# A change to a kernel

A Trainium2 kernel in raw Bass. Each change is traced through the code before it is run; then its result is given, and at the end why.

## The inputs

From the reference program:

~~~python
kernel_name = 'mk_seq_preln_d1_jaxref_r8_21dd88'
~~~

The reference program's inputs, by name, type and shape:

~~~text
L0_attn_h_t: float32 [8, 1024, 128]
L0_attn_W_DQ: float32 [128, 32]
L0_attn_b_DQ: float32 [32]
L0_attn_W_UQ: float32 [32, 1024]
L0_attn_b_UQ: float32 [1024]
L0_attn_W_DKV: float32 [128, 32]
L0_attn_b_DKV: float32 [32]
L0_attn_W_UK: float32 [32, 1024]
L0_attn_b_UK: float32 [1024]
L0_attn_W_UV: float32 [32, 1024]
L0_attn_b_UV: float32 [1024]
L0_attn_W_QR: float32 [32, 256]
L0_attn_b_QR: float32 [256]
L0_attn_W_KR: float32 [128, 32]
L0_attn_b_KR: float32 [32]
L0_attn_W_O: float32 [1024, 128]
L0_attn_b_O: float32 [128]
L0_ffn_w_gate: float32 [352, 128]
L0_ffn_w_up: float32 [352, 128]
L0_ffn_w_down: float32 [128, 352]
~~~

## The kernel

This version passes the check below. Parts that the changes do not touch are left out, as marked.

~~~python
from contextlib import ExitStack
import concourse.bass as bass
from concourse import mybir
F32 = mybir.dt.float32
F32R = mybir.dt.float32r
BF16 = mybir.dt.bfloat16
F16 = mybir.dt.float16
U32 = mybir.dt.uint32
ALU = mybir.AluOpType
ACT = mybir.ActivationFunctionType
AX = mybir.AxisListType
P = 128
# ... lines 13 to 19 left out
class Chain:
    def __init__(self, sem, per_pass):
# ... lines 22 to 27 stand in the diff
    def wait(self):
        if self.n:
            self.eng.wait_ge(self.sem, self.base + self.n)
    def link(self, ins):
        self.mark(ins)
        self.wait()
    def end(self):
        assert self.n == self.per_pass, (self.n, self.per_pass)
def mla_fp4_ffn_kernel(nc, x, W_DQ, b_DQ, W_UQ, b_UQ, W_DKV, b_DKV, W_UK, b_UK, W_UV, b_UV,
                       W_QR, b_QR, W_KR, b_KR, W_O, b_O, w_gate, w_up, w_down, out):
    B, S, D = x.shape
    DC = W_DQ.shape[1]
    DR = W_KR.shape[1]
    H = W_QR.shape[1] // DR
    DK = W_UQ.shape[1] // H
    I = w_gate.shape[0]
    LAT = DC + DR
    NT = S // P
# ... lines 46 to 53 left out
    IK = [(k, min(P, I - k)) for k in range(0, I, P)]
    NIK = len(IK)
    NB_H = I // FP4_BLOCK
# ... lines 57 to 60 left out
    with ExitStack() as ctx:
# ... lines 62 to 65 left out
        def sem(name):
            return ctx.enter_context(nc.semaphore(name))
        scores_ps = [bank(f"scores_ps{i}") for i in range(2)]
        rowmax_ps = [bank(f"rowmax_ps{i}") for i in range(2)]
        values_ps = [bank(f"values_ps{i}") for i in range(2)]
# ... lines 71 to 77 stand in the diff
        minus_half = sb("minus_half", [P, NT])
        wd = sb("wd", [P, 2 * LAT])
# ... lines 80 to 90 left out
        wdown_raw = sb("wdown_raw", [P, I])
# ... lines 92 to 100 left out
        wgu_t = sb("wgu_t", [P, 2, I])
        wdown_t = sb("wdown_t", [P, NIK, D])
        x_in = sb("x_in", [P, NT, D])
        stats = sb("stats", [P, NT, 6])
# ... lines 105 to 120 left out
        row_max = sb("row_max", [P, NT])
# ... lines 122 to 138 left out
        xq_t = sb("xq_t", [P, P])
        tanh_g = sb("tanh_g", [P, I])
        gated = sb("gated", [P, I])
        hidden = sb("hidden", [P, I])
        hq = sb("hq", [P, I])
# ... lines 144 to 146 left out
        quant_h = [sb(f"quant_h{i}", [P, n]) for i, n in enumerate((NB_H,) * 3 + (I, I))]
        x_loaded, w_loaded = sem("x_loaded"), sem("w_loaded")
        res_loaded = [sem(f"res_loaded{i}") for i in range(2)]
        out_stored = [sem(f"out_stored{i}") for i in range(2)]
        consts_ready, ident_zeroed, bias_low_moved = sem("consts_ready"), sem("ident_zeroed"), sem("bias_low_moved")
        setup_pe, setup_act, absorb_low, absorb_ready = sem("setup_pe"), sem("setup_act"), sem("absorb_low"), sem("absorb_ready")
        chain_s = Chain(sem("chain_s"), 9 * (2 * NIK + 1))
        var_ready, rstd_ready, xn_ready = sem("var_ready"), sem("rstd_ready"), sem("xn_ready")
        xn_transposed, xn_t_ready = sem("xn_transposed"), sem("xn_t_ready")
# ... lines 156 to 162 stand in the diff
        shift_ready, shift_loaded = sem("shift_ready"), sem("shift_loaded")
        scores_ready, prob_ready, prob_lo_ready = sem("scores_ready"), sem("prob_ready"), sem("prob_lo_ready")
        prob_used = [sem(f"prob_used{i}") for i in range(NRING)]
        values_used = [sem(f"values_used{i}") for i in range(2)]
        chain_h = Chain(sem("chain_h"), 2)
        ctx_transposed, ctx_t_ready = sem("ctx_transposed"), sem("ctx_t_ready")
# ... lines 169 to 178 stand in the diff
        class Quantizer:
            def __init__(self, chain, temps, src, dst):
# ... lines 181 to 188 left out
            def largest(self):
                self.chain.wait()
                self.chain.mark(nc.vector.tensor_reduce(self.max, self.src, AX.X, ALU.max, apply_absolute_value=True))
            def scales(self):
                self.chain.wait()
                self.chain.mark(nc.vector.tensor_scalar(self.scale, self.max, 1.0 / FP4_MAX, FP4_MIN_SCALE, ALU.mult, ALU.max))
            def invert(self):
                self.chain.wait()
                self.chain.mark(nc.vector.reciprocal(self.inv, self.scale))
            def divide(self):
                self.chain.wait()
                self.chain.mark(nc.vector.tensor_tensor(self.blocks(self.a), self.src, self.spread(self.inv), ALU.mult))
            def exponents(self):
                self.chain.wait()
                self.chain.mark(nc.vector.tensor_scalar(self.b.bitcast(U32), self.a.bitcast(U32), EXPONENT_BITS, None,
                                                        ALU.bitwise_and))
            def steps(self):
                self.chain.wait()
                self.chain.mark(nc.vector.tensor_scalar(self.b, self.b, 1.0, ROUND_HALF, ALU.max, ALU.mult))
            def add(self):
                self.chain.wait()
                self.chain.mark(nc.vector.scalar_tensor_tensor(out=self.a, in0=self.a, scalar=TIES_DOWN, in1=self.b,
                                                               op0=ALU.mult, op1=ALU.add))
            def subtract(self):
                self.chain.wait()
                self.chain.mark(nc.vector.tensor_tensor(self.a, self.a, self.b, ALU.subtract))
            def store(self):
                self.chain.wait()
                return nc.vector.tensor_tensor(self.dst, self.blocks(self.a), self.spread(self.scale), ALU.mult)
        def tile_of(b, h, stage):
            back = stage - 1
            bb, j = (b - 1, h - back) if h >= back else (b - 2, h - back + NT)
            return bb, j, b * H + h - NT - back
        def in_stage(b, h, stage):
            return not isinstance(b, int) or b * H + h - NT - (stage - 1) >= 0
# ... lines 224 to 233 left out
        def _(sp):
            count = [0]
            def load(dst, src):
                sp.dma_start(dst, src).then_inc(w_loaded, 16)
# ... lines 238 to 242 left out
            sp.dma_start(x_in[:, :, :], x[0].rearrange("(j p) d -> p j d", p=P)).then_inc(x_loaded, 16)
# ... lines 244 to 267 left out
            sp.dma_start(bo_row[:, :], row(b_O)).then_inc(out_stored[0], 16)
            sp.dma_start(bdkv_row[:, :], row(b_DKV)).then_inc(out_stored[1], 16)
            sp.wait_ge(absorb_low, 1)
            sp.dma_start(absorb[QK - 1:QK, :, 0, :].bitcast(F32), absorb_l[QK - 1:QK, :, :].bitcast(F32)).then_inc(bias_low_moved, 16)
            sp.dma_start(absorb[QK - 1:QK, :, 1, :].bitcast(F32), absorb_l[QK - 1:QK, :, :].bitcast(F32)).then_inc(bias_low_moved, 16)
            def load_x(b):
                sp.wait_ge(xn_ready, 2 * b)
                sp.dma_start(x_in[:, :, :], x[bass.ds(b, 1), :, :].rearrange("a (j p) d -> p (a j) d", p=P))\
                  .then_inc(x_loaded, 16)
            def load_shift(n, h):
                sp.wait_ge(shift_ready, 2 * (n + 1))
                for k, part in enumerate((shift_hi, shift_lo)):
                    sp.dma_start(q_lo[h % NQ][LAT + k:LAT + k + 1, :].bitcast(F32).rearrange("a (j s) -> a j s", s=P),
                                 part[:, :].bitcast(F32)).then_inc(shift_loaded, 16)
            def load_residual(b, j, i):
                sp.dma_start(x_res[:, j % 2, :], x[bass.ds(b, 1), j * P:(j + 1) * P, :].rearrange("a p d -> (a p) d"))\
                  .then_inc(res_loaded[j % 2], 16)
            def store(b, j, i):
                sp.wait_ge(y_ready, i + 1)
                sp.dma_start(out[bass.ds(b, 1), j * P:(j + 1) * P, :].rearrange("a p d -> (a p) d"), y[:, j % 2, :])\
                  .then_inc(out_stored[j % 2], 16)
            def batch(b, par):
                last = isinstance(b, int) and b == B - 1
                for h in range(H):
                    if in_stage(b, h, 1):
                        load_residual(*tile_of(b, h, 1))
                    if in_stage(b, h, 3):
                        store(*tile_of(b, h, 3))
                    if h == 3 and not (isinstance(b, int) and b + 2 >= B):
                        load_x(b + 2)
                    if not (last and h == H - 1):
                        load_shift(b * H + h + 1, (h + 1) % H)
            load_x(1)
            load_shift(0, 0)
            all_batches(sp, batch)
            for k in range(NT + 2):
                n = B * NT + k
                if k < NT:
                    if k >= 2:
                        sp.wait_ge(x2_ready, n - NT - 1)
                    load_residual(B - 1, k, n - NT)
                store((n - NT - 2) // NT, (n - NT - 2) % NT, n - NT - 2)
            for r in range(2):
                sp.wait_ge(out_stored[r], 16 * (B * NT // 2 + 1))
        @block.gpsimd
        def _(pool):
            pool.memset(ident[:, :], 0.0).then_inc(ident_zeroed, 1)
            pool.wait_ge(ident_zeroed, 1)
            pool.affine_select(out=ident[:, :], in_=ident[:, :], compare_op=ALU.not_equal, fill=1.0, base=0,
# ... lines 317 to 323 left out
            def batch(b, par):
                last = isinstance(b, int) and b == B - 1
                for h in range(H):
                    n = b * H + h
                    for u in range(NSTEP):
                        r = u % NRING
# ... lines 330 to 338 stand in the diff
            all_batches(pool, batch)
            for j in range(NT):
                inverse_std2((B - 1) * NT + j)
        @block.scalar
        def _(act):
# ... lines 344 to 346 left out
            for h in range(H):
                act.wait_ge(setup_pe, 2 * h + 1)
                for r in range(3):
                    nc.scalar.copy(head_t[:, r * DC:(r + 1) * DC], miscA[:, 0:DC])
                for r in range(2):
                    nc.scalar.copy(head_t[:, W3 + r:W3 + r + 1], miscA[:, DC:DC + 1])
                nc.scalar.copy(head_t[:, QK:QK + 2 * DC + 1], miscA[:, DC + 1:3 * DC + 2]).then_inc(setup_act, 1)
                act.wait_ge(setup_pe, 2 * h + 2)
                nc.scalar.mul(absorb_f[:, h, 0:DC], miscB[0:QK, 0:DC], SCALE).then_inc(setup_act, 1)
                at = h * DC % P
                nc.scalar.copy(wvo[at:at + DC, h * DC // P, :], miscB[0:DC, P:2 * P]).then_inc(setup_act, 1)
# ... lines 358 to 381 left out
            def copy_context_t(i, src):
                act.wait_ge(ctx_transposed, i + 1)
                nc.scalar.copy(context_t[:, :], src[:, 0:H * DC]).then_inc(ctx_t_ready, 1)
            def copy_xq_t(i, src):
# ... lines 386 to 392 stand in the diff
                full, m = (NIK - 1) * P, IK[-1][1]
                nc.scalar.copy(hq_t[:, 0:full], src[:, 0:full]).then_inc(hq_t_ready, 1)
                nc.scalar.copy(hq_t[0:m, full:full + P], src[0:m, full:full + P]).then_inc(hq_t_ready, 1)
            def batch(b, par):
                last = isinstance(b, int) and b == B - 1
                for h in range(H):
# ... lines 399 to 401 left out
                    for u in range(NSTEP):
# ... lines 403 to 407 left out
                            q_high(n + 2, h + 2, 1)
                        if u == 2 and in_stage(b, h, 1):
# ... lines 410 to 416 stand in the diff
                                if h == 3:
                                    keys_high(b + 1, nxt, half, misc[half])
                                if h == 4:
# ... lines 420 to 427 stand in the diff
                copy_xn_t(0, half, misc[half])
            for half in range(2):
# ... lines 430 to 436 left out
            nc.scalar.copy(wgu_t[:, 0, :], miscA[:, 0:I]).then_inc(setup_act, 1)
            nc.scalar.copy(wgu_t[:, 1, :], miscB[:, 0:I]).then_inc(setup_act, 1)
            act.wait_ge(setup_pe, 2 * H + 3)
            for t, (k, m) in enumerate(IK):
# ... lines 441 to 454 stand in the diff
                nc.vector.memset(row_sum_inv[:, half, :], 1.0).then_inc(values_used[half], 1)
            nc.vector.memset(ones_row[:, :], 1.0).then_inc(consts_ready, 1)
            nc.vector.memset(minus_half[:, :], -0.5).then_inc(consts_ready, 1)
            for r in range(2):
# ... lines 459 to 470 stand in the diff
                chain_ln.link(nc.vector.tensor_tensor(squares, stats[:, :, 2], stats[:, :, 5], ALU.add))
                nc.vector.tensor_scalar(mean[:, :], total, 0.5, None, ALU.mult)
                nc.vector.tensor_scalar(var, squares, 1.0 / D, LN_EPS, ALU.mult, ALU.add)
                chain_ln.link(nc.vector.scalar_tensor_tensor(out=between, in0=diff, scalar=0.25, in1=diff,
                                                             op0=ALU.mult, op1=ALU.mult))
                nc.vector.tensor_tensor(var_eps[:, :], var, between, ALU.add).then_inc(var_ready, 1)
                chain_ln.end()
            def normalize_x(b, half):
                dve.wait_ge(rstd_ready, b + 1)
                for j in range(half * NT // 2, (half + 1) * NT // 2):
                    ins = nc.vector.tensor_scalar(xn[:, j, :], x_in[:, j, :], mean[:, j:j + 1], rstd[:, j:j + 1],
                                                  ALU.subtract, ALU.mult)
                ins.then_inc(xn_ready, 1)
            def keys_low(b, par, half, src):
                dve.wait_ge(k_hi_ready, 6 * b + 3 * half + 3)
                nc.vector.scalar_tensor_tensor(out=keys[par][LAT:P, cols(half)], in0=src[LAT:P, :],
                                               scalar=bias_k[LAT:P, 0:1], in1=k_hi2[LAT:P, cols(half)],
                                               op0=ALU.add, op1=ALU.subtract).then_inc(k_lo_ready, 1)
            def cq_low(b, par, half, src):
                dve.wait_ge(cq_hi_ready, 2 * b + half + 1)
                rows = slice(DC, 2 * DC)
                nc.vector.scalar_tensor_tensor(out=cq[par][rows, cols(half)], in0=src[rows, :],
                                               scalar=bias_q[rows, 0:1], in1=cq[par][rows, cols(half)],
                                               op0=ALU.add, op1=ALU.subtract).then_inc(cq_ready, 1)
            def split_values(b, par):
# ... lines 496 to 504 left out
                nc.vector.tensor_tensor(lo, c_rest[:, :, :], mid, ALU.subtract).then_inc(c_ready, 1)
                chain_c.end()
            def q_low(n, h, half):
                dve.wait_ge(q_hi_ready, 2 * n + half + 1)
                nc.vector.tensor_tensor(q_lo[h % NQ][0:LAT, cols(half)], q_bank[half][0:LAT, :],
                                        q_hi[h % NQ][0:LAT, cols(half)], ALU.subtract).then_inc(q_lo_ready, 1)
# ... lines 511 to 514 left out
            def max_of_rows(n, h):
                dve.wait_ge(probe_reduced, NSTEP * (n + 1))
                nc.vector.tensor_reduce(row_max[:, :], tile_max[:, h % 2, :, :], AX.X, ALU.max).then_inc(max_ready, 1)
            def shift(n):
                dve.wait_ge(max_transposed, n + 1)
                nc.vector.tensor_scalar(shift_hi[:, :], miscA[0:NT, 0:P], -1.0, None, ALU.mult).then_inc(shift_ready, 1)
                dve.wait_ge(shift_ready, 2 * n + 1)
                nc.vector.scalar_tensor_tensor(out=shift_lo[:, :], in0=miscA[0:NT, 0:P], scalar=-1.0, in1=shift_hi[:, :],
                                               op0=ALU.mult, op1=ALU.subtract).then_inc(shift_ready, 1)
            def normalize(n, h, par, half):
# ... lines 525 to 530 left out
                chain_h.link(nc.vector.reciprocal(row_sum_inv[:, half, :], acc[:, :, 3 * DC]))
                nc.vector.tensor_tensor(context[par][:, 4 * half:4 * half + 4, h * DC:(h + 1) * DC], ctx_sum[:, half, :, :],
                                        row_sum_inv[:, half, :].unsqueeze(2).to_broadcast([P, 4, DC]),
                                        ALU.mult).then_inc(values_used[half], 1)
            def residual(b, j, i, src):
                dve.wait_ge(attn_out, i + 1)
                dve.wait_ge(res_loaded[j % 2], 16 * (b * (NT // 2) + j // 2 + 1))
                nc.vector.tensor_tensor(x2[:, j % NX2, :], src[:, 0:D], x_res[:, j % 2, :], ALU.add).then_inc(x2_ready, 1)
            def statistics2(j, i):
                chain_x.begin(dve, i)
                dve.wait_ge(x2_ready, i + 1)
                chain_x.mark(nc.vector.bn_stats(stats2[:, :], x2[:, j % NX2, :]))
            def aggregate2():
                chain_x.mark(nc.vector.bn_aggr(mean_var2[:, :], stats2[:, :]))
            def variance2(i):
                chain_x.wait()
                nc.vector.tensor_scalar(var_eps2[:, :], mean_var2[:, 1:2], LN_EPS, None, ALU.add).then_inc(var2_ready, 1)
            def normalize_x2(j, i):
                dve.wait_ge(rstd2_ready, i + 1)
# ... lines 550 to 563 stand in the diff
                nc.vector.tensor_tensor(y[:, j % 2, :], src[:, 0:D], x2[:, j % NX2, :], ALU.add).then_inc(y_ready, 1)
            xquant = Quantizer(chain_x, quant_x, x2n[:, :], xq[:, :])
            hquant = Quantizer(chain_h2, quant_h, hidden[:, :], hq[:, :])
            def batch(b, par):
                last = isinstance(b, int) and b == B - 1
                for h in range(H):
# ... lines 570 to 572 left out
                    s1, s2, s3 = (in_stage(b, h, k) for k in (1, 2, 3))
                    def probe_step(u):
                        ahead, k = (u + PLEAD) // NSTEP, (u + PLEAD) % NSTEP
                        if not (last and h + ahead >= H):
                            probe_max(n + ahead, h + ahead, k)
                    probe_step(0)
                    if not (last and h + 2 >= H):
# ... lines 580 to 587 stand in the diff
                    probe_step(4)
                    if not (isinstance(b, int) and b == 0 and h == 0):
                        normalize(n - 1, (h - 1) % H, par if h > 0 else nxt, 1)
# ... lines 591 to 596 stand in the diff
                            nc.vector.memset(row_max[:, :], 0.0)
                    probe_step(6)
# ... lines 599 to 646 stand in the diff
                                keys_low(b + 1, nxt, half, misc[half])
                            if h == 4:
# ... lines 649 to 677 stand in the diff
            dve.wait_ge(setup_act, 3 * H + 2)
            nc.vector.tensor_tensor(absorb_l[2 * DC:QK, :, :], absorb_f[2 * DC:QK, :, :], absorb[2 * DC:QK, :, 0, :],
                                    ALU.subtract).then_inc(absorb_low, 1)
# ... lines 681 to 693 left out
            shift(0)
            chain_s.begin(dve, 0)
            for t in range(2 * NIK + 1):
# ... lines 697 to 701 left out
                for part in (wquant.largest, wquant.scales, wquant.invert, wquant.divide, wquant.exponents,
                             wquant.steps, wquant.add, wquant.subtract):
                    part()
                chain_s.mark(wquant.store())
# ... lines 706 to 738 stand in the diff
            tr = nc.tensor.transpose
# ... lines 740 to 744 left out
            def project_keys(b, half, dst):
                pe.wait_ge(xn_t_ready, 2 * b + half + 1)
                mm(dst[:, :], wd[:, :], xn_t[:, cols(half)], start=True, stop=True).then_inc(k_projected, 1)
# ... lines 748 to 750 left out
            def project_cq(b, half, dst):
                mm(dst[0:3 * DC, :], wdq[:, :], xn_t[:, cols(half)], start=True, stop=True).then_inc(cq_projected, 1)
# ... lines 753 to 774 left out
            def turn_max(n):
                pe.wait_ge(max_ready, n + 1)
                tr(miscA[0:NT, 0:P], row_max[:, :], ident[:, :]).then_inc(max_transposed, 1)
# ... lines 778 to 788 left out
            def values(n, v, par):
# ... lines 790 to 794 left out
                for s in range(4):
                    blk = slice(s * P, (s + 1) * P)
                    mm(values_ps[half][:, s * CW:(s + 1) * CW], prob_hi[:, r, blk], cval[par][:, t, 0:CW],
                       start=(t == 0 and s == 0), stop=False, skip_group_check=True)
                    last = mm(values_ps[half][:, s * CW + DC:(s + 1) * CW], prob_lo[:, r, blk], cval[par][:, t, DC:CW],
                              start=False, stop=(t == NT - 1), skip_group_check=True)
                last.then_inc(prob_used[r], 1)
            def turn_context(b, j, par, dst):
                pe.wait_ge(values_used[j // 4], (b + 1) * H + 1)
                for k in range(2):
                    last = tr(dst[:, k * P:(k + 1) * P], context[par][:, j, k * P:(k + 1) * P], ident[:, :])
                last.then_inc(ctx_transposed, 1)
            def attention_out(i, dst):
                pe.wait_ge(ctx_t_ready, i + 1)
                for k in range(2):
                    mm(dst[:, 0:D], context_t[:, k * P:(k + 1) * P], wvo[:, k, :], start=(k == 0), stop=False)
                mm(dst[:, 0:D], ones_row[:, :], bias_row[:, :], start=False, stop=True).then_inc(attn_out, 1)
            def turn_xq(i, dst):
                pe.wait_ge(xq_ready, i + 1)
# ... lines 814 to 820 stand in the diff
                for t, (k, m) in enumerate(IK):
                    last = tr(dst[0:m, t * P:(t + 1) * P], hq[:, k:k + m], ident[:, :])
                last.then_inc(hq_transposed, 1)
            def down_out(i, dst):
                pe.wait_ge(hq_t_ready, 2 * (i + 1))
                for t, (k, m) in enumerate(IK):
                    last = mm(dst[:, 0:D], hq_t[0:m, t * P:(t + 1) * P], wdown_t[0:m, t, :],
                              start=(t == 0), stop=(t == NIK - 1))
                last.then_inc(down, 1)
            def batch(b, par):
                last = isinstance(b, int) and b == B - 1
                for h in range(H):
# ... lines 833 to 835 left out
                    s1, s2, s3 = (in_stage(b, h, k) for k in (1, 2, 3))
                    for u in range(NSTEP):
                        score(n, h, u, par)
# ... lines 839 to 849 stand in the diff
                            elif s1:
                                pe.wait_ge(xq_t_ready, i)
                            if s1:
                                turn_context(b - 1, h, nxt, STEADY[0])
                        if u == 4 and s1:
                            if not (last and h + 2 >= H):
                                q_read(n + 2, 1)
                            attention_out(i, STEADY[1])
# ... lines 858 to 870 stand in the diff
                                for half in range(2):
# ... lines 872 to 877 left out
                        if u == 12:
# ... lines 879 to 887 left out
                            if not (last and h + 1 >= H):
# ... lines 889 to 899 stand in the diff
                                project_q((h + 3) % H, 0, par if h + 3 < H else nxt)
# ... lines 901 to 909 left out
            mm(scores_ps[1][:, 0:DC], ones_row[:, :], bdkv_row[:, :], start=True, stop=True)
            for h in range(H):
# ... lines 912 to 914 left out
                tr(miscA[:, 0:W], wuq[:, hc], ident[0:W, 0:W])
                tr(miscA[:, W:W + DC], wuk[:, hc], ident[0:DC, 0:DC])
                tr(miscA[:, W + DC:2 * W + DC], wuv[:, hc], ident[0:W, 0:W]).then_inc(setup_pe, 1)
# ... lines 918 to 922 left out
            mm(scores_ps[0][0:1, 0:D], ones_row[:, 0:1], bo_row[:, :], start=False, stop=True).then_inc(setup_pe, 1)
# ... lines 924 to 949 left out
            pe.wait_ge(chain_s.sem, chain_s.per_pass)
# ... lines 951 to 960 left out
            all_batches(pe, batch)
# ... lines 962 to 985 stand in the diff
_OUTS = [((8, 1024, 128), 'float32')]
# ... lines 987 to 1004 left out
~~~

## The check

Each version is built for the chip and then run in the instruction-level simulator with its race detector on. The run must end, and the outputs must be finite and agree with the reference within bounds. A version can fail by a data race, a semaphore race, a deadlock, NaN or inf, wrong values, a read of memory that it has not written, or a refusal by the build. The simulator fills memory that was never written with NaN and refuses most reads of bytes that still belong to an earlier tile.

## Change 1, to the kernel above

~~~diff
--- before.py
+++ after.py
@@ -22,6 +22,8 @@
         self.sem, self.per_pass = sem, per_pass
     def begin(self, eng, index):
         self.eng, self.base, self.n = eng, index * self.per_pass, 0
+    def resume(self, eng, index, n):
+        self.eng, self.base, self.n = eng, index * self.per_pass, n
     def mark(self, ins):
         self.n += 1
         ins.then_inc(self.sem, 1)
@@ -71,7 +73,7 @@
         miscA, miscB = bank("miscA"), bank("miscB")
         misc = [miscA, miscB]
         q_bank = [miscB, miscA]
-        STEADY = (miscB, miscA, miscB, miscB, miscA, miscA, miscA)
+        STEADY = (miscB, miscA, miscB, miscB, miscA, miscB, miscA)
         TAIL = (rowmax_ps[0], rowmax_ps[1], scores_ps[0], miscB, miscA, scores_ps[1], values_ps[0])
         ident = sb("ident", [P, P])
         ones_row = sb("ones_row", [1, P])
@@ -156,7 +158,7 @@
         k_projected, k_hi_ready, k_lo_ready = sem("k_projected"), sem("k_hi_ready"), sem("k_lo_ready")
         cq_projected, cq_hi_ready, cq_ready = sem("cq_projected"), sem("cq_hi_ready"), sem("cq_ready")
         c_projected, c_ready = sem("c_projected"), sem("c_ready")
-        chain_ln, chain_c = Chain(sem("chain_ln"), 3), Chain(sem("chain_c"), 4)
+        chain_ln, chain_c = Chain(sem("chain_ln"), 4), Chain(sem("chain_c"), 4)
         q_projected, q_hi_ready, q_lo_ready = sem("q_projected"), sem("q_hi_ready"), sem("q_lo_ready")
         probe_ready, probe_reduced = sem("probe_ready"), sem("probe_reduced")
         max_ready, max_transposed = sem("max_ready"), sem("max_transposed")
@@ -169,10 +171,11 @@
         attn_out, x2_ready = sem("attn_out"), sem("x2_ready")
         var2_ready, rstd2_ready = sem("var2_ready"), sem("rstd2_ready")
         xq_ready, xq_transposed, xq_t_ready = sem("xq_ready"), sem("xq_transposed"), sem("xq_t_ready")
-        gate_up, tanh_ready, gate_up_used, hq_ready = sem("gate_up"), sem("tanh_ready"), sem("gate_up_used"), sem("hq_ready")
+        gate_up, tanh_ready, gated_ready = sem("gate_up"), sem("tanh_ready"), sem("gated_ready")
+        hidden_ready, hq_ready = sem("hidden_ready"), sem("hq_ready")
         hq_transposed, hq_t_ready = sem("hq_transposed"), sem("hq_t_ready")
         down, y_ready = sem("down"), sem("y_ready")
-        chain_x, chain_h2 = Chain(sem("chain_x"), 11), Chain(sem("chain_h2"), 9)
+        chain_x, chain_h2 = Chain(sem("chain_x"), 11), Chain(sem("chain_h2"), 8)
         N_LOADS = 29
         def cols(half):
             return slice(half * HALF, (half + 1) * HALF)
@@ -330,9 +333,9 @@
                         pool.wait_ge(prob_ready, NSTEP * n + u + 1)
                         pool.tensor_tensor(prob_lo[:, r, :], prob[:, r, :], prob_hi[:, r, :], ALU.subtract)\
                             .then_inc(prob_lo_ready, 1)
-                        if u == 5 and in_stage(b, h, 1):
+                        if u == 6 and in_stage(b, h, 1):
                             inverse_std2(n - NT)
-                        if u == 5 and h == 0 and not last:
+                        if u == 10 and h == 0 and not last:
                             inverse_std(b + 1)
             pool.wait_ge(consts_ready, 9)
             inverse_std(0)
@@ -386,7 +389,7 @@
                 act.wait_ge(xq_transposed, i + 1)
                 nc.scalar.copy(xq_t[:, :], src[:, 0:P]).then_inc(xq_t_ready, 1)
             def tanh(i, src):
-                act.wait_ge(gate_up, i + 1)
+                act.wait_ge(gate_up, 2 * i + 1)
                 nc.scalar.activation(tanh_g[:, :], src[:, 0:I], ACT.Tanh, scale=0.5).then_inc(tanh_ready, 1)
             def copy_hq_t(i, src):
                 act.wait_ge(hq_transposed, i + 1)
@@ -410,7 +413,9 @@
                             copy_context_t(i, STEADY[0])
                         if u == 6 and in_stage(b, h, 2):
                             tanh(i - 1, STEADY[3])
-                        if u == 9 and not last:
+                        if u == 9 and in_stage(b, h, 3):
+                            copy_hq_t(i - 2, STEADY[5])
+                        if u == 10 and not last:
                             if h in (1, 2):
                                 copy_xn_t(b + 1, h - 1, miscA)
                             for half in range(2):
@@ -420,8 +425,6 @@
                                     cq_high(b + 1, nxt, half, misc[half])
                         if u == 13 and in_stage(b, h, 1):
                             copy_xq_t(i, STEADY[2])
-                        if u == 15 and in_stage(b, h, 2):
-                            copy_hq_t(i - 1, STEADY[5])
                         if u == 15 and not (last and h + 3 >= H):
                             q_high(n + 3, h + 3, 0)
             for half in range(2):
@@ -441,14 +444,16 @@
                 nc.scalar.copy(wdown_t[0:m, t, :], scores_ps[0][0:m, t * P:(t + 1) * P]).then_inc(setup_act, 1)
             q_high(2, 2, 0)
             all_batches(act, batch)
-            for k in range(NT + 1):
+            copy_context_t((B - 1) * NT, TAIL[0])
+            for k in range(NT + 2):
                 i = (B - 1) * NT + k
-                if k < NT:
-                    copy_context_t(i, TAIL[0])
-                tanh(i - 1, TAIL[3])
+                if k < NT + 1:
+                    tanh(i - 1, TAIL[3])
+                if k + 1 < NT:
+                    copy_context_t(i + 1, TAIL[0])
+                copy_hq_t(i - 2, TAIL[5])
                 if k < NT:
                     copy_xq_t(i, TAIL[2])
-                copy_hq_t(i - 1, TAIL[5])
         @block.vector
         def _(dve):
             for half in range(2):
@@ -459,12 +464,18 @@
                 nc.vector.memset(keys_one[r][LAT:LAT + 2, :].bitcast(F32), 1.0).then_inc(consts_ready, 1)
                 nc.vector.memset(cq[r][3 * DC:QK, :].bitcast(F32), 1.0).then_inc(consts_ready, 1)
                 nc.vector.memset(cval[r][:, :, 3 * DC:CW], 1.0).then_inc(consts_ready, 1)
+            def row_statistics(b, half):
+                chain_ln.begin(dve, b)
+                chain_ln.n = half
+                if half == 0:
+                    dve.wait_ge(x_loaded, 16 * (b + 1))
+                for j in range(half * NT // 2, (half + 1) * NT // 2):
+                    ins = nc.vector.bn_stats(stats[:, j, :], x_in[:, j, :])
+                chain_ln.mark(ins)
             def statistics(b):
                 chain_ln.begin(dve, b)
-                dve.wait_ge(x_loaded, 16 * (b + 1))
-                for j in range(NT):
-                    ins = nc.vector.bn_stats(stats[:, j, :], x_in[:, j, :])
-                chain_ln.link(ins)
+                chain_ln.n = 2
+                chain_ln.wait()
                 total, diff, squares, var, between = (ln_tmp[:, k, :] for k in range(5))
                 nc.vector.tensor_tensor(total, stats[:, :, 1], stats[:, :, 4], ALU.add)
                 nc.vector.tensor_tensor(diff, stats[:, :, 1], stats[:, :, 4], ALU.subtract)
@@ -550,14 +561,18 @@
                 chain_x.mark(nc.vector.tensor_scalar(x2n[:, :], x2[:, j % NX2, :], mean_var2[:, 0:1], rstd2[:, 0:1],
                                                      ALU.subtract, ALU.mult))
             def gate(i, gate_ps):
+                dve.wait_ge(tanh_ready, i + 1)
+                nc.vector.scalar_tensor_tensor(out=gated[:, :], in0=tanh_g[:, :], scalar=1.0,
+                                               in1=gate_ps[:, 0:I], op0=ALU.add, op1=ALU.mult).then_inc(gated_ready, 1)
+            def up(i, up_ps):
+                dve.wait_ge(gate_up, 2 * (i + 1))
+                dve.wait_ge(gated_ready, i + 1)
+                nc.vector.scalar_tensor_tensor(out=hidden[:, :], in0=gated[:, :], scalar=0.5, in1=up_ps[:, 0:I],
+                                               op0=ALU.mult, op1=ALU.mult).then_inc(hidden_ready, 1)
+            def largest_hidden(i):
                 chain_h2.begin(dve, i)
-                dve.wait_ge(tanh_ready, i + 1)
-                chain_h2.mark(nc.vector.scalar_tensor_tensor(out=gated[:, :], in0=tanh_g[:, :], scalar=1.0,
-                                                             in1=gate_ps[:, 0:I], op0=ALU.add, op1=ALU.mult))
-            def up(up_ps):
-                chain_h2.wait()
-                nc.vector.scalar_tensor_tensor(out=hidden[:, :], in0=gated[:, :], scalar=0.5, in1=up_ps[:, 0:I],
-                                               op0=ALU.mult, op1=ALU.mult).then_inc(gate_up_used, 1)
+                dve.wait_ge(hidden_ready, i + 1)
+                hquant.largest()
             def add_out(b, j, i, src):
                 dve.wait_ge(down, i + 1)
                 dve.wait_ge(out_stored[j % 2], 16 * (b * (NT // 2) + j // 2 + 1))
@@ -580,8 +595,15 @@
                         q_low(n + 2, h + 2, 0)
                     probe_step(1)
                     if s3:
-                        add_out(*tile_of(b, h, 3), STEADY[6])
+                        chain_h2.resume(dve, i - 2, 3)
+                        hquant.divide()
                     probe_step(2)
+                    if s3:
+                        hquant.exponents()
+                    if h == 0 and not last:
+                        row_statistics(b + 1, 0)
+                    if s3:
+                        hquant.steps()
                     probe_step(3)
                     if not (last and h + 2 >= H):
                         q_low(n + 2, h + 2, 1)
@@ -591,6 +613,9 @@
                     probe_step(5)
                     if s1:
                         residual(*tile_of(b, h, 1), STEADY[1])
+                    if s3:
+                        hquant.add()
+                    if s1:
                         statistics2(h, i)
                         chain_x.wait()
                         if last and h == H - 1:
@@ -599,48 +624,34 @@
                     if s1:
                         aggregate2()
                     if h == 0 and not last:
-                        statistics(b + 1)
+                        row_statistics(b + 1, 1)
+                    if s3:
+                        hquant.subtract()
                     if s1:
                         variance2(i)
                     probe_step(7)
+                    if s3:
+                        hquant.store().then_inc(hq_ready, 1)
+                        chain_h2.end()
+                    probe_step(8)
                     if s2:
                         gate(i - 1, STEADY[3])
                     if s1:
                         normalize_x2(h, i)
+                    probe_step(9)
                     if s2:
-                        up(STEADY[4])
+                        up(i - 1, STEADY[4])
                     if s1:
                         xquant.largest()
-                    probe_step(8)
-                    if s2:
-                        dve.wait_ge(gate_up_used, i)
-                        hquant.largest()
+                    if h == 0 and not last:
+                        statistics(b + 1)
+                    probe_step(10)
                     if s1:
                         xquant.scales()
-                    if s2:
-                        hquant.scales()
-                    if s1:
-                        xquant.invert()
                     if h in (1, 2) and not last:
                         normalize_x(b + 1, h - 1)
-                    probe_step(9)
-                    if s2:
-                        hquant.invert()
-                    if s1:
-                        xquant.divide()
-                    if s2:
-                        hquant.divide()
-                    if s1:
-                        xquant.exponents()
-                    probe_step(10)
-                    if s2:
-                        hquant.exponents()
-                    if s1:
-                        xquant.steps()
-                    if s2:
-                        hquant.steps()
-                    if s1:
-                        xquant.add()
+                    if s1:
+                        xquant.invert()
                     if not last:
                         for half in range(2):
                             if h == 3:
@@ -649,29 +660,40 @@
                                 cq_low(b + 1, nxt, half, misc[half])
                         if h == 5:
                             split_values(b + 1, nxt)
+                    if s1:
+                        xquant.divide()
                     probe_step(11)
+                    if s1:
+                        xquant.exponents()
                     if not (last and h + 1 >= H):
                         max_of_rows(n + 1, h + 1)
-                    if s2:
-                        hquant.add()
+                    if s1:
+                        xquant.steps()
+                    probe_step(12)
+                    if s1:
+                        xquant.add()
+                    if not (last and h + 1 >= H):
+                        shift(n + 1)
                     if s1:
                         xquant.subtract()
-                    probe_step(12)
-                    if s2:
-                        hquant.subtract()
+                    probe_step(13)
                     if s1:
                         xquant.store().then_inc(xq_ready, 1)
                         chain_x.end()
-                    if not (last and h + 1 >= H):
-                        shift(n + 1)
-                    probe_step(13)
-                    if s2:
-                        hquant.store().then_inc(hq_ready, 1)
-                        chain_h2.end()
                     normalize(n, h, par, 0)
                     probe_step(14)
+                    if s2:
+                        largest_hidden(i - 1)
                     probe_step(15)
+                    if s2:
+                        hquant.scales()
+                    if s3:
+                        add_out(*tile_of(b, h, 3), STEADY[6])
+                    if s2:
+                        hquant.invert()
             dve.wait_ge(consts_ready, 9)
+            row_statistics(0, 0)
+            row_statistics(0, 1)
             statistics(0)
             normalize_x(0, 0)
             normalize_x(0, 1)
@@ -706,33 +728,63 @@
             chain_s.end()
             all_batches(dve, batch)
             normalize(B * H - 1, H - 1, 1, 1)
+            def front(k):
+                residual(B - 1, k, (B - 1) * NT + k, TAIL[1])
+                statistics2(k, (B - 1) * NT + k)
+                chain_x.wait()
+            front(0)
+            nc.vector.memset(row_max[:, :], 0.0)
+            aggregate2()
+            variance2((B - 1) * NT)
             for k in range(NT + 2):
                 i = (B - 1) * NT + k
                 s1, s2 = k < NT, k < NT + 1
-                add_out((i - 2) // NT, (i - 2) % NT, i - 2, TAIL[6])
                 if s1:
-                    residual(B - 1, k, i, TAIL[1])
-                    statistics2(k, i)
-                    chain_x.wait()
-                    aggregate2()
-                    variance2(i)
+                    normalize_x2(k, i)
+                chain_h2.resume(dve, i - 2, 3)
+                hquant.divide()
+                if s1:
+                    xquant.largest()
+                hquant.exponents()
+                if s1:
+                    xquant.scales()
+                hquant.steps()
+                if s1:
+                    xquant.invert()
+                hquant.add()
+                if s1:
+                    xquant.divide()
+                hquant.subtract()
+                if s1:
+                    xquant.exponents()
+                hquant.store().then_inc(hq_ready, 1)
+                chain_h2.end()
+                if s1:
+                    xquant.steps()
                 if s2:
                     gate(i - 1, TAIL[3])
                 if s1:
-                    normalize_x2(k, i)
+                    xquant.add()
                 if s2:
-                    up(TAIL[4])
-                    dve.wait_ge(gate_up_used, i)
-                for part in ("largest", "scales", "invert", "divide", "exponents", "steps", "add", "subtract"):
-                    for quant, on in ((xquant, s1), (hquant, s2)):
-                        if on:
-                            {"largest": quant.largest, "scales": quant.scales, "invert": quant.invert,
-                             "divide": quant.divide, "exponents": quant.exponents, "steps": quant.steps,
-                             "add": quant.add, "subtract": quant.subtract}[part]()
+                    up(i - 1, TAIL[4])
+                if s1:
+                    xquant.subtract()
+                if s2:
+                    largest_hidden(i - 1)
                 if s1:
                     xquant.store().then_inc(xq_ready, 1)
+                    chain_x.end()
                 if s2:
-                    hquant.store().then_inc(hq_ready, 1)
+                    hquant.scales()
+                if k + 1 < NT:
+                    front(k + 1)
+                if s2:
+                    hquant.invert()
+                if k + 1 < NT:
+                    aggregate2()
+                add_out((i - 2) // NT, (i - 2) % NT, i - 2, TAIL[6])
+                if k + 1 < NT:
+                    variance2(i + 1)
         @block.tensor
         def _(pe):
             mm = nc.tensor.matmul
@@ -814,7 +866,7 @@
                 tr(dst[:, 0:P], xq[:, :], ident[:, :]).then_inc(xq_transposed, 1)
             def gate_and_up(i, gate_dst, up_dst):
                 pe.wait_ge(xq_t_ready, i + 1)
-                mm(gate_dst[:, 0:I], xq_t[:, :], wgu_t[:, 0, :], start=True, stop=True)
+                mm(gate_dst[:, 0:I], xq_t[:, :], wgu_t[:, 0, :], start=True, stop=True).then_inc(gate_up, 1)
                 mm(up_dst[:, 0:I], xq_t[:, :], wgu_t[:, 1, :], start=True, stop=True).then_inc(gate_up, 1)
             def turn_hq(i, dst):
                 pe.wait_ge(hq_ready, i + 1)
@@ -839,11 +891,9 @@
                         ahead, k = (u + PLEAD) // NSTEP, (u + PLEAD) % NSTEP
                         if not (last and h + ahead >= H):
                             probe(n + ahead, (h + ahead) % H, k, par if h + ahead < H else nxt)
-                        if u == 0 and s3:
-                            down_out(i - 2, STEADY[6])
                         if u == 2:
-                            if s3:
-                                pe.wait_ge(y_ready, i - 1)
+                            if in_stage(b, h, 4):
+                                pe.wait_ge(y_ready, i - 2)
                             if not (last and h + 2 >= H):
                                 project_q((h + 2) % H, 1, par if h + 2 < H else nxt)
                                 q_read(n + 2, 0)
@@ -858,13 +908,18 @@
                         if u == 6 and s2:
                             pe.wait_ge(x2_ready, i + 1)
                             gate_and_up(i - 1, STEADY[3], STEADY[4])
-                        if u == 9:
+                        if u == 9 and s3:
+                            pe.wait_ge(gated_ready, i)
+                            turn_hq(i - 2, STEADY[5])
+                        if u == 10:
                             if s2:
-                                pe.wait_ge(gate_up_used, i)
+                                pe.wait_ge(hidden_ready, i)
                             elif s1:
                                 pe.wait_ge(x2_ready, i + 1)
                             elif not last:
                                 q_read(n + 2, 1)
+                            if s3:
+                                pe.wait_ge(hq_t_ready, 2 * (i - 1))
                             if not last:
                                 if h in (1, 2):
                                     transpose_xn(b + 1, h - 1, miscA)
@@ -889,11 +944,12 @@
                                 turn_max(n + 1)
                         if u == 13 and s1:
                             turn_xq(i, STEADY[2])
-                        if u == 15:
+                        if u == 14:
                             if not (last and h + 1 >= H):
                                 pe.wait_ge(shift_ready, 2 * (n + 2))
-                            if s2:
-                                turn_hq(i - 1, STEADY[5])
+                            if s3:
+                                down_out(i - 2, STEADY[6])
+                        if u == 15:
                             if not (last and h + 3 >= H):
                                 if s1:
                                     pe.wait_ge(xq_t_ready, i + 1)
@@ -962,24 +1018,22 @@
             for u in range(LAG):
                 values(B * H - 1, NSTEP - LAG + u, 1)
             pe.wait_ge(values_used[0], B * H + 1)
+            turn_context(B - 1, 0, 1, TAIL[0])
+            attention_out((B - 1) * NT, TAIL[1])
             for k in range(NT + 2):
                 i = (B - 1) * NT + k
-                s1, s2 = k < NT, k < NT + 1
-                if k > 0:
-                    pe.wait_ge(y_ready, i - 2)
+                pe.wait_ge(y_ready, i - 2)
+                if k < NT + 1:
+                    pe.wait_ge(hidden_ready, i - 1)
+                    gate_and_up(i - 1, TAIL[3], TAIL[4])
+                if k + 1 < NT:
+                    turn_context(B - 1, k + 1, 1, TAIL[0])
+                    pe.wait_ge(x2_ready, i + 1)
+                    attention_out(i + 1, TAIL[1])
+                turn_hq(i - 2, TAIL[5])
+                if k < NT:
+                    turn_xq(i, TAIL[2])
                 down_out(i - 2, TAIL[6])
-                if s1:
-                    turn_context(B - 1, k, 1, TAIL[0])
-                    if k > 0:
-                        pe.wait_ge(x2_ready, i)
-                    attention_out(i, TAIL[1])
-                if s2:
-                    pe.wait_ge(gate_up_used, i - 1)
-                    gate_and_up(i - 1, TAIL[3], TAIL[4])
-                if s1:
-                    turn_xq(i, TAIL[2])
-                if s2:
-                    turn_hq(i - 1, TAIL[5])
 _INS = ['h_t', 'W_DQ', 'b_DQ', 'W_UQ', 'b_UQ', 'W_DKV', 'b_DKV', 'W_UK', 'b_UK', 'W_UV', 'b_UV', 'W_QR', 'b_QR',
         'W_KR', 'b_KR', 'W_O', 'b_O']
 _INS = [f'L0_attn_{n}' for n in _INS] + ['L0_ffn_w_gate', 'L0_ffn_w_up', 'L0_ffn_w_down']
~~~

### Trace

1. Hunks in order.
   - `Chain.resume` is added.
   - `STEADY[5]` (hq transpose) moves from miscA to miscB.
   - `chain_ln` goes 3→4 and `chain_h2` 9→8; `gated_ready` and `hidden_ready` replace `gate_up_used`.
   - Pool's `inverse_std2` moves to u=6 and `inverse_std` to u=10.
   - `tanh` waits `gate_up` at `2 * i + 1`.
   - ACT's `copy_hq_t` moves to stage 3, u=9; the xn/keys/cq copies move to u=10; the ACT tail is reordered.
   - `row_statistics` is split off; `gate`, `up` and `largest_hidden` are recast.
   - The DVE batch spreads the h quantizer over two heads and puts `add_out` after `probe_step(15)`.
   - The DVE tail gains `front(k)` and a new order.
   - PE: `gate_up` counts two per tile, `turn_hq` is at u=9, `down_out` at u=14, and the tail is reordered.
   - SP is untouched.

2. Do the chain counts agree?
   - `chain_ln`: `row_statistics(b,0)` marks 1, `row_statistics(b,1)` starts from n=1 and marks 2, `statistics` waits base+2, and its two links make 4.
   - `chain_h2`: largest, scales, invert make 3; `resume(dve, i - 2, 3)` then adds divide, exponents, steps, add, subtract, making 8. The next head's `i - 2` names the tile this head calls `i - 1`.
   - `chain_x`: stats, aggr, normalize and eight quantizer marks make 11, also in the tail, where `end()` precedes `front(k + 1)`.
   All the constants match.

3. `gate_up` now rises by 2 per tile: tanh of tile t waits 2t+1, `up` waits 2t+2. Both increments come from PE matmuls, which the Trainium skill's TensorE page says complete in program order. These waits are consistent.

4. Is miscB safe with hq in it? In one head, context is written at u=2 and copied by ACT (`ctx_t_ready`, awaited in `attention_out`). Gate is written at u=6 and read by tanh and then DVE `gate`. At u=9 PE does `pe.wait_ge(gated_ready, i)`, covering tile i-1, before `turn_hq`. At u=10 `pe.wait_ge(hq_t_ready, 2 * (i - 1))` covers ACT's read of tile i-2 before later use. Those waits close miscB.

5. Is miscA safe with down at u=14? `turn_max` writes it at u=12, and `shift_ready >= 2 * (n + 2)` is awaited at u=14 before `down_out`. The next listed use is `project_q` half 1 at the following head's u=2, behind `y_ready >= i - 2` under `in_stage(b, h, 4)`. That covers the previous head's down tile, numbered i-3 there. Closed.

6. hq reuse: DVE `store` of the next tile comes at the next head's step 7, after `add_out` waited `down`, which PE issues after `turn_hq`. Ordered transitively. For hidden, `up` writes after step 9 and `divide` reads at the next head's step 1, both on DVE, and `exponents` waits for `divide`'s mark before the next `up`. `tanh_g` is rewritten only after PE awaited `hidden_ready` of the earlier tile. No fault here.

7. Does x2 live long enough? `add_out` of tile i-2 now follows `residual` of tile i, and in the tail follows `front(k + 1)`, so four tiles live there. NX2 stands in left-out lines, so this cannot be settled.

8. Does the batch still move with `add_out` at step 15? SP's order per head is `load_residual`, `store`, then `load_shift`. `store` of tile i-2 now waits for DVE after step 15, which needs `down` from PE u=14, which needs `shift_ready` from DVE step 12. `load_shift(n+1)` is delayed to the head's end, but nothing printed on that path needs it earlier. `load_residual` of tile i comes after the previous head's `store` of tile i-3, whose `add_out` precedes this head's `residual`. The steady loop advances.

9. Does the same hold in the tail? SP's unchanged lines per k are:
   `load_residual(B - 1, k, n - NT)`, then
   `store((n - NT - 2) // NT, (n - NT - 2) % NT, n - NT - 2)`,
   and `store` begins with `sp.wait_ge(y_ready, i + 1)`.
   With B=8, NT=8 (out is 8×1024×128) and H=8 (as the index of `tile_of` implies), k=0 has i=56. SP loads the residual of tile 56, then waits `y_ready >= 55`, which is tile 54. Only afterwards, at k=1, does it load the residual of tile 57.

10. Was tile 54 finished in the batch? The last head has b=7, h=7: `tile_of(7, 7, 3)` gives 7·8+7-8-2 = 53. So the batch's last `add_out` leaves `y_ready` at 54, and tile 54 belongs to tail k=0.

11. The DVE tail: `front(0)` takes tile 56, whose load was issued. In iteration k=0, after the quantizer steps, `if k + 1 < NT: front(k + 1)` runs `residual(B - 1, 1, 57, TAIL[1])`, and only several lines later comes `add_out((i - 2) // NT, (i - 2) % NT, i - 2, TAIL[6])` for tile 54.
    `residual` waits `res_loaded[j % 2] >= 16 * (b * (NT // 2) + j // 2 + 1)`, which is `res_loaded[1] >= 16*(7*4+0+1) = 464`. Batches issued odd tiles of b=0..6, 28 loads, giving 448. The missing 16 comes only from SP's tail load of tile 57.

12. Can anything break the circle? DVE holds at `res_loaded[1] >= 464` before `add_out(54)`. SP holds at `y_ready >= 55` before issuing the load of tile 57. `y_ready` is incremented only in `add_out`, on the same in-order DVE queue behind the blocked wait. In the old tail `add_out` came first in each iteration, ahead of `residual`, so SP was released. A hidden extra increment of `res_loaded` would contradict the exact count in `residual`. The cycle is certain on every schedule.

13. PE's tail adds no relief: it can run `attention_out(57)` and `down_out(54)`, yet neither increments `y_ready` or `res_loaded`.

14. Ranking: the tail cycle between SP and DVE at k=0 is certain. The x2 ring is undecided, and tail use of it beyond k=0 is never reached. The forecast is a hang after the last batch, with outputs from tile 54 on never stored.

Verdict before the run: it deadlocks (chance of passing: 4 in 100).

### Result

The version deadlocked.

~~~text
DeadlockException: Deadlock detected!
simulate(): machine quiescent with 26 timeline(s) still parked — deadlock:
  core 0 I-13567: parked on SemWait { wait: SyncWait { sync_type: semaphore, id: 103, ant_name: Some("res_loaded1"), wait_mode: sem_ge_imm, wait_value: Some(464), wait_reg: None }, receive_overhead_ns: 7 }
  core 0 I-28512: parked on SemWait { wait: SyncWait { sync_type: semaphore, id: 169, ant_name: Some("y_ready"), wait_mode: sem_ge_imm, wait_value: Some(55), wait_reg: None }, receive_overhead_ns: 12 }
  core 0 I-2856: parked on SemWait { wait: SyncWait { sync_type: semaphore, id: 156, ant_name: Some("var2_ready"), wait_mode: sem_ge_imm, wait_value: Some(58), wait_reg: None }, receive_overhead_ns: 35 }
[cut]
~~~

## Trying a fix

Steps 9 to 12 found this fault. The wait on `res_loaded1` for 464 is `residual` of tile 57 inside `front(1)`; `y_ready` for 55 is what SP's `store` of tile 54 waits for, and PE's tail at k=1 too. The message is cut after three of 26. Issuing each residual load one tile earlier keeps the new DVE order.

~~~diff
--- before.py
+++ after.py
@@ -304,10 +304,10 @@
             load_shift(0, 0)
             all_batches(sp, batch)
+            load_residual(B - 1, 0, (B - 1) * NT)
             for k in range(NT + 2):
                 n = B * NT + k
-                if k < NT:
-                    if k >= 2:
-                        sp.wait_ge(x2_ready, n - NT - 1)
-                    load_residual(B - 1, k, n - NT)
+                if k + 1 < NT:
+                    sp.wait_ge(x2_ready, n - NT)
+                    load_residual(B - 1, k + 1, n - NT + 1)
                 store((n - NT - 2) // NT, (n - NT - 2) % NT, n - NT - 2)
             for r in range(2):
~~~

Tile 57 is now loaded before SP waits for tile 54. Each load waits until `x2_ready` shows that the tile two back, in the same `x_res` slot, was read; that `residual` precedes `front(k + 1)` on DVE, so no new circle forms. Load counts are unchanged. The remaining risk is `x2`: four tiles live in the tail, likely fitting since `NX2` is named apart from the two-slot rings, but its value is left out. Other tail races may also show. Chance of passing: 83 in 100.

The patched version passed the check.

The run confirms that the earlier loads end the deadlock and that four live `x2` tiles work in the simulator; the patched version was not run on a chip. The patch cures the fault and gives up no part of the change. "Each load waits" is false: `load_residual(B - 1, 0, (B - 1) * NT)` has no `x2_ready` wait. It is safe because the last batch `store` ahead of it waits for `y_ready` 54, and on DVE that `add_out` follows the `residual` of tile 54, the last reader of the slot. Moving `add_out` ahead of `front(k + 1)` would, by the code, also break the circle (not run).

## Why change 1 failed

The deciding rule comes from the code: each queue stops at its own wait, so a load placed behind the wait for an older tile's finish cannot serve work that stands ahead of that finish on the other queue. The Trainium skill's page on debugging hangs lists an unsatisfiable set of waits as a hang cause, so a chip would hang too (not run).

The trace in hindsight. The forecast was right. Steps 9 to 12 decided it, and the message bears them out.

Step 9 took H=8 from `tile_of` rather than a printed line; the awaited counts depend only on B and NT and do not test it, but `tile_of`'s index `b * H + h - NT - back` names tile j of batch bb only if H equals NT. Step 7 left open whether NX2 holds four live tiles. The patched version keeps that DVE order, changes neither NX2 nor any access to `x2` and passed, so the ring suffices in the simulator. Step 8's reading that the batch advances is borne out, since the printed waits on `res_loaded1` and `y_ready` belong to the tail. The trace named no second fault, and the run showed none.

To carry over. When a consumer is reordered to start the next tile before finishing an older one, walk the unchanged loading queue in its own order and check that the newer load is not issued behind a wait for the older tile's finish, the drain loop included.
